# A change to a kernel

A Trainium2 kernel in raw Bass. Each change is traced through the code before it is run; then its result is given, and at the end why.

## The inputs

From the reference program:

~~~python
kernel_name = 'mk_flamingo_gated_d4_seqx_r4_a23e6f'
~~~

The reference program's inputs, by name, type and shape:

~~~text
x: float32 [8, 256, 256]
ctx_1024: float32 [8, 256, 256]
mask_BxS2_bf1: bool [8, 256]
g_xattn: float32 [4]
g_ffn: float32 [4]
L0_ffn_w_gate: float32 [704, 256]
L0_ffn_w_up: float32 [704, 256]
L0_ffn_w_down: float32 [256, 704]
L1_xattn_Wq: float32 [256, 1024]
L1_xattn_Wk: float32 [256, 1024]
L1_xattn_Wv: float32 [256, 1024]
L1_xattn_Wo: float32 [1024, 256]
L1_xattn_bo: float32 [256]
L1_ffn_gate_W: float32 [8, 256]
L1_ffn_w1_e: float32 [8, 256, 1024]
L1_ffn_w3_e: float32 [8, 256, 1024]
L1_ffn_w2_e: float32 [8, 1024, 256]
L1_ffn_w1_s: float32 [8, 256, 128]
L1_ffn_w3_s: float32 [8, 256, 128]
L1_ffn_w2_s: float32 [8, 128, 256]
L2_xattn_W_out: float32 [256, 256]
L2_xattn_b_out: float32 [256]
L2_ffn_w_gate: float32 [768, 256]
L2_ffn_w_up: float32 [768, 256]
L2_ffn_w_down: float32 [256, 768]
L3_ffn_w_gate: float32 [1024, 256]
L3_ffn_w_up: float32 [1024, 256]
L3_ffn_w_down: float32 [256, 1024]
~~~

## The kernel

This version passes the check below. Parts that the changes do not touch are left out, as marked.

~~~python
from contextlib import ExitStack
import concourse.bass as bass
from concourse import mybir
P = 128
F32 = mybir.dt.float32
F32R = mybir.dt.float32r
BF16 = mybir.dt.bfloat16
U32 = mybir.dt.uint32
I32 = mybir.dt.int32
I16 = mybir.dt.int16
U16 = mybir.dt.uint16
U8 = mybir.dt.uint8
# ... lines 13 to 16 left out
TILES = B * S // P
# ... lines 18 to 22 left out
class Chain:
    def __init__(self, sem, per):
        self.sem, self.per = sem, per
    def turn(self, eng, n):
        self.eng, self.n, self.j = eng, n, 0
        return self
    def link(self, ins):
        ins.then_inc(self.sem, 1)
        self.j += 1
        assert self.j <= self.per
        self.eng.wait_ge(self.sem, self.n * self.per + self.j)
# ... lines 34 to 38 left out
    def sem(self, name):
        return self.ctx.enter_context(self.nc.semaphore(name))
# ... lines 41 to 63 left out
    def sem(self, name):
        self.sems.append(self.nc.alloc_semaphore(f"{self.name}_{name}"))
        return self.sems[-1]
# ... lines 67 to 80 left out
def schedule(eng, n, steps):
    most = max(lag for lag, _ in steps)
    def turn(u, par):
        for lag, step in steps:
# ... lines 85 to 100 left out
class Norm:
    def __init__(self, core, st, slots=2):
        self.core, self.nc, self.slots = core, core.nc, slots
# ... lines 104 to 147 left out
    def vector_apply(self, dve, t, par):
        dve.wait_ge(self.rstd_ready, t + 1)
        self.nc.vector.tensor_scalar(self.core.xn[:, t, :], self.core.x[:, t, :], self.mv[:, par, 0:1],
# ... lines 151 to 192 left out
        before = [b + c for b, c in zip(self.base, self.count)]
# ... lines 194 to 208 left out
        core.c_list = nc.dram_tensor("turned_context", [B, P, KD, S], F32, kind="Internal").ap()
        self.c_list = core.c_list
        st = Stage(nc, ctx, "kv")
# ... lines 212 to 282 left out
def stage_fast_attention(nc, core, ins):
# ... lines 284 to 286 left out
    with ExitStack() as ctx:
        first = Norm(core, Stage(nc, ctx, "load"), 4)
        st = Stage(nc, ctx, "fa")
# ... lines 290 to 323 left out
        def _(pe):
# ... lines 325 to 333 left out
            def score(b):
# ... lines 335 to 337 left out
                for ct in range(KD):
                    for h in range(2):
                        last = nc.tensor.matmul(ps_s[:, b % 2, ct, :], core.xn[:, 2 * b + h, ct * P:(ct + 1) * P],
# ... lines 341 to 469 left out
    def __init__(self, nc, st, name, width, once=False):
# ... lines 471 to 530 left out
        st = Stage(nc, ctx, "f4n")
# ... lines 532 to 548 left out
def stage_fp4_ffn(nc, core, ins):
# ... lines 550 to 555 left out
    with ExitStack() as outer:
# ... lines 557 to 561 left out
        with ExitStack() as ctx:
# ... lines 563 to 587 left out
            def _(dve):
# ... lines 589 to 626 left out
                for n in range(2):
                    quant_x.find_max(dve, n, core.xn[:, n, :])
# ... lines 629 to 631 left out
                    quant_x.divide(dve, n, core.xn[:, n, :])
# ... lines 633 to 687 left out
        with ExitStack() as ctx:
# ... lines 689 to 828 left out
            def _(dve):
# ... lines 830 to 839 left out
                quant.find_max(dve, 2, core.xn[:, 2, :])
# ... lines 841 to 843 left out
                quant.divide(dve, 2, core.xn[:, 2, :])
# ... lines 845 to 848 left out
                for t in range(TILES):
# ... lines 850 to 852 left out
                    if more:
                        quant.find_max(dve, n, core.xn[:, n, :])
# ... lines 855 to 865 left out
                    if more:
                        quant.divide(dve, n, core.xn[:, n, :])
# ... lines 868 to 892 left out
def stage_cross_attention(nc, core, ins):
# ... lines 894 to 900 left out
    with ExitStack() as ctx:
        st = Stage(nc, ctx, "ca")
# ... lines 903 to 923 left out
        def walk(scores, fill, turn, weigh):
            fill(0, "x", 0)
            fill(0, "q", 0)
            def between(b, slot):
# ... lines 928 to 930 left out
                if b + 1 < B:
                    if slot == 0:
                        fill(b + 1, "x", 0)
                    elif slot in (3, 5, 8, 10):
                        fill(b + 1, "q", (3, 5, 8, 10).index(slot))
                if b >= 1:
                    if slot in (6, 9):
                        fill(b - 1, "o", slot // 9)
                    elif slot == 11:
# ... lines 940 to 969 left out
        def _(pe):
            wm, wt = Walk(main, pe), Walk(turned, pe)
            xT_bank, q_bank, eT_bank = {}, {}, {}
            def fill(b, kind, n):
# ... lines 974 to 976 left out
                if kind == "x":
                    ps, filled, xT_bank[b] = wm.fill()
                    for kt in range(KD):
                        for h in range(2):
                            last = nc.tensor.transpose(ps[:, (2 * kt + h) * P:(2 * kt + h + 1) * P],
                                                       core.xn[:, 2 * b + h, kt * P:(kt + 1) * P], core.ident[:, :])
                elif kind == "q":
# ... lines 984 to 1083 left out
        def _(dve):
# ... lines 1085 to 1090 left out
            def fill(b, kind, n):
# ... lines 1092 to 1094 left out
                elif kind == "o":
# ... lines 1096 to 1136 left out
                b, p = divmod(g, PAIRS)
                dve.wait_ge(av_done, g + 1)
                nc.vector.tensor_copy(aoT[:, b % 2, p, :], ps_av[g % 2][:, 0:S]).then_inc(ao_ready, 1)
            def first_scores(g):
                scores(g)
                if g == 1:
                    normalise(0)
            walk(first_scores, fill, turn, weigh)
        @block.gpsimd
        def _(pool):
            pool.wait_ge(bias_ready, 1)
            with pool.Fori(0, TILES) as t:
                nc.gpsimd.tensor_tensor(core.x[:, t, :], core.x[:, t, :], bias[:, :], ALU.add).then_inc(bias_added, 1)
            norm.gpsimd_all(pool)
class NextWeights:
    def __init__(self, nc, core, ins, ctx):
        st = Stage(nc, ctx, "nw")
        int_ff, bit_ff = ins["L2_ffn_w_gate"].shape[0], ins["L3_ffn_w_gate"].shape[0]
        self.int_wT, self.int_wdT = st.sb("int_wT", [P, 2, KD, int_ff]), st.sb("int_wdT", [P, int_ff // P, D])
        self.bit_wT = st.sb("bit_wT", [P, 2, KD, bit_ff], BF16)
        self.bit_wdT = st.sb("bit_wdT", [P, bit_ff // P, D], BF16)
        self.bit_scale = st.sb("bit_scale", [P, 3])
        self.x_max = st.sb("x_max", [P, TILES])
        self.local_const, self.local_in = st.sem("local_const"), st.sem("local_in")
class LocalParts:
    DH, RT = 16, 4
    def __init__(self, nc, core, ins, ctx):
        self.nc, self.ins, self.core = nc, ins, core
        st = Stage(nc, ctx, "lp")
        self.const, self.loaded = core.next_weights.local_const, core.next_weights.local_in
        self.wo, self.bias = st.sb("wo", [P, KD, D]), st.sb("bias", [P, D])
        self.ident16 = st.sb("ident16", [P, P], BF16)
        self.masks = st.sb("masks", [P, 2, 4, P], BF16)
        self.own = st.sb("own", [P, 2])
        self.ones = st.sb("ones", [P, 2, 2, self.DH])
    def load(self, sp):
        sp.dma_start(self.wo[:, :, :], self.ins["L2_xattn_W_out"].rearrange("(r p) k -> p r k", p=P)
                     ).then_inc(self.loaded, 16)
        sp.dma_start(self.bias[:, :], self.ins["L2_xattn_b_out"].partition_broadcast(P)).then_inc(self.loaded, 16)
    def gpsimd_constants(self, pool):
        nc, const, RT, DH, W = self.nc, self.const, self.RT, self.DH, 64
        R = P // RT
        own, ones, masks = self.own, self.ones, self.masks
        nc.gpsimd.memset(own[:, :], 1.0).then_inc(const, 1)
        nc.gpsimd.memset(ones[:, :, :, :], 0.0).then_inc(const, 1)
        nc.gpsimd.memset(masks[:, :, :, :], 0.0).then_inc(const, 1)
        pool.wait_ge(const, 3)
        for h in range(2):
            nc.gpsimd.memset(ones[:, h, h, :], 1.0).then_inc(const, 1)
        for r in range(RT):
            part = own[R * r:R * (r + 1), :]
            nc.gpsimd.affine_select(out=part, in_=part, compare_op=ALU.is_ge, fill=0.0, base=0,
                                    pattern=[[-DH, 2]], channel_multiplier=1).then_inc(const, 1)
            pool.wait_ge(const, 6 + 2 * r)
            nc.gpsimd.affine_select(out=part, in_=part, compare_op=ALU.is_ge, fill=0.0, base=DH - 1,
                                    pattern=[[DH, 2]], channel_multiplier=-1).then_inc(const, 1)
        for h in range(2):
            pool.wait_ge(const, 13 + h)
            half = masks[h * W:(h + 1) * W, :, :, :]
            nc.gpsimd.affine_select(out=half, in_=half, compare_op=ALU.is_ge, fill=NEG, base=W,
                                    pattern=[[0, 2], [0, 4], [-1, P]], channel_multiplier=1).then_inc(const, 1)
        pool.wait_ge(const, 15)
        nc.gpsimd.memset(masks[:, 0, 0:KD, 0:W], NEG).then_inc(const, 1)
        nc.gpsimd.tensor_copy(self.ident16[:, :], self.core.ident[:, :]).then_inc(const, 1)
    def wait_constants(self, eng):
        eng.wait_ge(self.const, 17)
def stage_moe(nc, core, ins):
    E = ins["L1_ffn_gate_W"].shape[0]
    F = ins["L1_ffn_w1_e"].shape[2]
    TOP = 2
    NS = ins["L1_ffn_w1_s"].shape[0]
    ALPHA = 0.5
    FT = F // P
    FH = FT // 2
    EARLY = 9
    LATE = TILES - EARLY
    ADDED = (2, 3, 3, 3, 2, 2, 1)
    next_w = core.next_weights
    BLOCK, WMAX = 32, 7.0
    INT_FT = next_w.int_wdT.shape[1]
# ... lines 1217 to 1222 stand in the diff
    y_list = nc.dram_tensor("moe_y_list", [ROWS, D], F32, kind="Internal").ap()
    with ExitStack() as ctx:
        st = Stage(nc, ctx, "me")
        norm = Norm(core, st)
        slot = st.sb("slot", [P, TILES, TOP], U32)
        gate = st.sb("gate", [P, TILES, TOP])
        shared_gate = st.sb("shared_gate", [P, 1])
        table = st.sb("table", [1, E + 1], I32)
        gw = st.sb("gw", [E, D])
        gwT = st.sb("gwT", [P, KD, E])
        xT = st.sb("xT", [P, KD, TILES * P])
        zeros = st.sb("zeros", [P, D])
        logits, shifted = st.sb("logits", [P, TILES, E]), st.sb("shifted", [P, TILES, E])
        top_logit = st.sb("top_logit", [P, TILES])
        ex, total, rtotal = st.sb("ex", [P, TILES, E]), st.sb("total", [P, TILES]), st.sb("rtotal", [P, TILES])
        prob = st.sb("prob", [P, TILES, E])
        best, where = st.sb("best", [P, TILES, 8]), st.sb("where", [P, TILES, 8], U32)
        expert = st.sb("expert", [P, TILES, TOP])
        iota_i, iota_e = st.sb("iota_i", [P, E], I32), st.sb("iota_e", [P, E])
        chosen = st.sb("chosen", [P, TOP, TILES, E])
        both = st.sb("both", [P, TILES, E], BF16)
        before = st.sb("before", [P, P], BF16)
        ones = st.sb("ones", [P, P], BF16)
        ranks, sums = st.sb("ranks", [P, TILES, E]), st.sb("tile_sums", [P, TILES, E])
        scan = st.sb("scan", [P, 5, TILES, E])
        tiles = st.sb("tiles", [P, 4, E])
        starts = st.sb("starts", [P, 5, E + 1])
        place = st.sb("place", [P, 3, TILES, E])
        picked, slot_f = st.sb("chosen_place", [P, TOP, TILES, E]), st.sb("slot_f", [P, TILES, TOP])
        rows = st.sb("rows", [P, BUFS, TOP, D])
        w13s, w2s = st.sb("w13s", [P, 2, KD, F]), st.sb("w2s", [P, FT, D])
        w13, w2 = st.sb("w13", [P, 2, 2, KD, F]), st.sb("w2", [P, 2, FT, D])
        x_tile, x_turned = st.sb("x_tile", [P, D]), st.sb("x_turned", [P, KD, P])
        sg, h = st.sb("sg", [P, 2, FH * P]), st.sb("h", [P, 2, FH, P])
        y = st.sb("y", [P, D])
        pieces = [w13[:, 1, 0, :, :].rearrange("p k f -> p (k f)"), w13[:, 1, 1, :, :].rearrange("p k f -> p (k f)"),
                  w2[:, 1, :, :].rearrange("p k d -> p (k d)")]
        int_w = [piece[:, 0:INT_N] for piece in pieces]
        amax, ws, wr = (st.sb(n, [P, NB]) for n in ("amax", "ws", "wr"))
        ps_g, ps_u = ([st.ps(f"ps_{n}{c}", [P, 512]) for c in range(2)] for n in "gu")
        ps_x, ps_y, ps_l, ps_r = (st.ps(n, [P, 512]) for n in ("ps_x", "ps_y", "ps_l", "ps_r"))
        gw_in, ws_in, w_in = st.sem("gw_in"), st.sem("ws_in"), [st.sem(f"w_in{j}") for j in range(2)]
        const, cleared = st.sem("const"), st.sem("cleared")
# ... lines 1266 to 1272 stand in the diff
        late_gate_ps, late_up_ps, late_silu, late_y_ps, late_y_read = (st.sem(n) for n in (
            "late_gate_ps", "late_up_ps", "late_silu", "late_y_ps", "late_y_read"))
        late_h = [st.sem(f"late_h{c}") for c in range(2)]
        int_in, int_ready = [st.sem(f"int_in{w}") for w in range(3)], st.sem("int_ready")
        next_ps, next_copied = st.sem("next_ps"), st.sem("next_copied")
        y_out, listed_out = st.sem("y_out"), st.sem("listed_out")
        rows_in, adds, x_done = [st.sem(f"rows_in{j}") for j in range(BUFS)], Chain(st.sem("adds"), 1), st.sem("x_done")
        block = ctx.enter_context(nc.Block())
        def int_parts(w):
            if w < 2:
                return [([int_w[w][:, n * D + kt * P:n * D + (kt + 1) * P] for n in range(r0, r0 + 3)],
                         next_w.int_wT[:, w, kt, r0 * P:(r0 + 3) * P])
                        for kt in range(KD) for r0 in range(0, INT_FT, 3)]
            ff = INT_FT * P
            return [([int_w[2][:, n * ff + kt * P:n * ff + (kt + 1) * P] for n in range(2)],
                     next_w.int_wdT[:, kt, :]) for kt in range(INT_FT)]
        next_banks = (ps_l, ps_x)
        sizes = [len(int_parts(w)) for w in range(3)]
        first_part = [sum(sizes[:w]) for w in range(4)]
        def bound(eng, e):
            return eng.value_load(table[0:1, bass.ds(e, 1)], min_val=0 if eng in (nc.sync, nc.tensor) else 1,
                                  max_val=LAST)
        @block.sync
        def _(sp):
            def weights(e, buf):
                sp.dma_start(w13[:, buf, 0, :, :], ins["L1_ffn_w1_e"].rearrange("e (k p) f -> p e k f", p=P)[:, e, :, :]
                             ).then_inc(w_in[buf], 16)
                sp.dma_start(w13[:, buf, 1, :, :], ins["L1_ffn_w3_e"].rearrange("e (k p) f -> p e k f", p=P)[:, e, :, :]
                             ).then_inc(w_in[buf], 16)
                sp.dma_start(w2[:, buf, :, :], ins["L1_ffn_w2_e"].rearrange("e (k p) d -> p e k d", p=P)[:, e, :, :]
                             ).then_inc(w_in[buf], 16)
            x_tiles = x_list.rearrange("(t p) d -> p t d", p=P)
            def load_x(k):
                sp.dma_start(x_tile[:, :], x_tiles[:, k, :]).then_inc(x_in, 16)
            def segment(e, e_next):
                lo, hi = bound(sp, e), bound(sp, e + 1)
                behind = nc.s_assert_within(lo + 1, 1, LAST)
                sp.wait_ge(x_ps, behind)
                load_x(behind)
                if e_next is not None:
                    sp.wait_ge(y_ps, lo + EARLY)
                    weights(*e_next)
                with sp.Fori(behind, hi) as k:
                    sp.wait_ge(x_ps, k + 1)
                    load_x(k + 1)
            sp.dma_start(gw[:, :], ins["L1_ffn_gate_W"]).then_inc(gw_in, 16)
            for n, shared in enumerate(("L1_ffn_w1_s", "L1_ffn_w3_s")):
                for k in range(KD):
                    sp.dma_start(w13s[:, n, k, :].rearrange("p (n f) -> p n f", n=NS),
                                 ins[shared].rearrange("n (k p) f -> p k n f", p=P)[:, k, :, :]).then_inc(ws_in, 16)
            sp.dma_start(w2s[:, :, :], ins["L1_ffn_w2_s"].rearrange("n f d -> f n d")).then_inc(ws_in, 16)
            sp.wait_ge(const, 1)
            sp.dma_start(x_list.rearrange("(t p) d -> p t d", p=P),
                         zeros[:, :].unsqueeze(1).broadcast_to([P, LAST + 1, D])).then_inc(cleared, 16)
            sp.dma_start(y_list[TOP * TILES * P:ROWS, :].rearrange("(t p) d -> p t d", p=P),
                         zeros[:, :].unsqueeze(1).broadcast_to([P, E + 1, D])).then_inc(cleared, 16)
            for w, name in enumerate(("L2_ffn_w_gate", "L2_ffn_w_up", "L2_ffn_w_down")):
                sp.dma_start(int_w[w].rearrange("p (n k) -> p n k", k=ins[name].shape[1]),
                             ins[name].rearrange("(n p) k -> p n k", p=P)).then_inc(int_in[w], 16)
            weights(0, 0)
            core.local.load(sp)
# ... lines 1334 to 1340 stand in the diff
                segment(2 * i + 1, (2 * i + 2, 0))
                segment(2 * i + 2, (2 * i + 3, 1))
            segment(E - 1, None)
            sp.wait_ge(cleared, 32)
        @block.tensor
        def _(pe):
            def gate_up(c, w, x, done):
                for n, ps in ((0, ps_g[c]), (1, ps_u[c])):
                    for j in range(FH):
                        f = (c * FH + j) * P
                        for kt in range(KD):
                            last = nc.tensor.matmul(ps[:, j * P:(j + 1) * P], w[:, n, kt, f:f + P], x[:, kt, :],
                                                    start=(kt == 0), stop=(kt == KD - 1))
                    last.then_inc(done[n], 1)
            def down(c, w):
                for j in range(FH):
                    f = c * FH + j
                    last = nc.tensor.matmul(ps_y[:, 0:D], h[:, c, j, :], w[:, f, :], start=(f == 0), stop=(f == FT - 1))
                return last
            def turn_x(k):
                pe.wait_ge(x_in, 16 * (k + 1))
                for kt in range(KD):
                    last = nc.tensor.transpose(ps_x[:, kt * P:(kt + 1) * P], x_tile[:, kt * P:(kt + 1) * P],
                                               core.ident[:, :])
                last.then_inc(x_ps, 1)
            def early(t):
                for c in range(2):
                    if t >= 1:
                        pe.wait_ge(h_ready[c], t)
                    gate_up(c, w13s, xT[:, :, t * P:(t + 1) * P], (gate_ps, up_ps))
                if t >= 1:
                    pe.wait_ge(y_read, t)
                pe.wait_ge(h_ready[0], t + 1)
                down(0, w2s)
                pe.wait_ge(h_ready[1], t + 1)
                down(1, w2s).then_inc(y_ps, 1)
            def listed(k, buf):
                pe.wait_ge(x_ready, k + 1)
                for c in range(2):
                    pe.wait_ge(h_ready[c], k + EARLY)
                    gate_up(c, w13[:, buf, :, :, :], x_turned, (gate_ps, up_ps))
                pe.wait_ge(y_read, k + EARLY)
                pe.wait_ge(h_ready[0], k + (EARLY + 1))
                down(0, w2[:, buf, :, :])
                turn_x(k + 1)
                pe.wait_ge(h_ready[1], k + (EARLY + 1))
                down(1, w2[:, buf, :, :]).then_inc(y_ps, 1)
            def late(i):
                for c in range(2):
                    if i >= 1:
                        pe.wait_ge(late_h[c], i)
                    t = EARLY + i
                    gate_up(c, w13s, xT[:, :, t * P:(t + 1) * P], (late_gate_ps, late_up_ps))
                if i >= 1:
                    pe.wait_ge(late_y_read, i)
                pe.wait_ge(late_h[0], i + 1)
                down(0, w2s)
                pe.wait_ge(late_h[1], i + 1)
                down(1, w2s).then_inc(late_y_ps, 1)
            def segment(e, buf, arrived):
                lo, hi = bound(pe, e), bound(pe, e + 1)
                with pe.Fori(lo, hi) as k:
                    pe.wait_ge(w_in[buf], arrived)
                    listed(k, buf)
            def turn_int(w):
                pe.wait_ge(int_ready, w + 1)
                for g, (blocks, _) in enumerate(int_parts(w), first_part[w]):
                    if g >= 2:
                        pe.wait_ge(next_copied, g - 1)
                    for j, src in enumerate(blocks):
                        last = nc.tensor.transpose(next_banks[g % 2][:, j * P:(j + 1) * P], src, core.ident[:, :])
                    last.then_inc(next_ps, 1)
            banks = (ps_g[0], ps_g[1], ps_u[0], ps_u[1])
            for n in range(TILES // 2):
                if n >= 4:
                    pe.wait_ge(xT_ready, n - 3)
                for kt in range(KD):
                    for m in range(2):
                        last = nc.tensor.transpose(banks[n % 4][:, (2 * kt + m) * P:(2 * kt + m + 1) * P],
                                                   core.xn[:, 2 * n + m, kt * P:(kt + 1) * P], core.ident[:, :])
# ... lines 1421 to 1508 left out
        def _(dve):
# ... lines 1510 to 1533 left out
            def add_rows(t):
# ... lines 1535 to 1537 left out
                dve.wait_ge(rows_in[t % BUFS], 16 * TOP * (t // BUFS + 1))
# ... lines 1539 to 1545 left out
            link = steps.turn(dve, 0).link
# ... lines 1547 to 1575 left out
            def choose_experts():
# ... lines 1577 to 1586 left out
                link(nc.vector.tensor_scalar(gate[:, :, :], best[:, :, 0:TOP], core.tg[:, 5:6], 1.0 - ALPHA,
                                             ALU.mult, ALU.mult))
                link(nc.vector.tensor_copy(expert[:, :, :], where[:, :, 0:TOP]))
                for j in range(TOP):
# ... lines 1591 to 1593 left out
                                        ).then_inc(both_ready, 1)
            def scan_counts():
                dve.wait_ge(counts_ps, 1)
                link(nc.vector.tensor_copy(ranks[:, :, :].rearrange("p t e -> p (t e)"), ps_r[:, 0:TILES * E]))
                link(nc.vector.tensor_copy(sums[:, :, :].rearrange("p t e -> p (t e)"), ps_r[:, TILES * E:2 * TILES * E]))
                link(nc.vector.tensor_copy(scan[:, 0, :, :], sums[:, :, :]))
                for k in range(4):
                    d = 1 << k
                    link(nc.vector.tensor_copy(scan[:, k + 1, 0:d, :], scan[:, k, 0:d, :]))
                    link(nc.vector.tensor_tensor(scan[:, k + 1, d:TILES, :], scan[:, k, d:TILES, :],
                                                 scan[:, k, 0:TILES - d, :], ALU.add))
            def place_tokens():
                counts = scan[:, 4, TILES - 1, :]
                link(nc.vector.tensor_scalar(tiles[:, 0, :], counts, 1.0 / P, (P - 1) / (2.0 * P), ALU.mult, ALU.add))
                link(nc.vector.tensor_scalar(tiles[:, 1, :], tiles[:, 0, :], MAGIC, None, ALU.add))
                link(nc.vector.tensor_scalar(tiles[:, 2, :], tiles[:, 1, :], MAGIC, 1.0, ALU.subtract, ALU.max))
                link(nc.vector.memset(starts[:, 0, 0:1], 0.0))
                link(nc.vector.tensor_copy(starts[:, 0, 1:E + 1], tiles[:, 2, :]))
                for k in range(4):
                    d = 1 << k
                    link(nc.vector.tensor_copy(starts[:, k + 1, 0:d], starts[:, k, 0:d]))
                    link(nc.vector.tensor_tensor(starts[:, k + 1, d:E + 1], starts[:, k, d:E + 1],
                                                 starts[:, k, 0:E + 1 - d], ALU.add))
                first = starts[:, 4, :]
                link(nc.vector.tensor_copy(table[:, :], first[0:1, :]))
                link(nc.vector.tensor_tensor(place[:, 0, :, :], scan[:, 4, :, :], sums[:, :, :], ALU.subtract))
                link(nc.vector.tensor_tensor(place[:, 1, :, :], place[:, 0, :, :], ranks[:, :, :], ALU.add))
                link(nc.vector.scalar_tensor_tensor(place[:, 2, :, :], first[:, 0:E].unsqueeze(1).broadcast_to([P, TILES, E]),
                                                    float(P), place[:, 1, :, :], ALU.mult, ALU.add))
                for j in range(TOP):
                    link(nc.vector.tensor_tensor(picked[:, j, :, :], chosen[:, j, :, :], place[:, 2, :, :], ALU.mult))
                    link(nc.vector.tensor_reduce(slot_f[:, :, j], picked[:, j, :, :], AX.X, ALU.add))
                nc.vector.tensor_copy(slot[:, :, :], slot_f[:, :, :]).then_inc(slots_ready, 1)
            shift_logits()
            early(0)
            choose_experts()
            early(1)
            early(2)
            scan_counts()
            early(3)
            place_tokens()
            def divide_and_round(w):
                int_divide(w)
                int_round(w)
            int_max(0)
            early(4, lambda: int_scale(0), lambda: divide_and_round(0))
            int_multiply(0)
            int_max(1)
            early(5, lambda: int_scale(1), lambda: divide_and_round(1))
            int_multiply(1)
            int_max(2)
            early(6, lambda: int_scale(2), lambda: divide_and_round(2))
            int_multiply(2)
            early(7)
            early(8)
            end = bound(dve, E)
            listed(0)
            with dve.Fori(1, end) as k:
                listed(k)
            core.vector_wait(dve, y_out, 16 * end)
            core.vector_inc(listed_out)
            t = 0
            for i in range(LATE):
                for c in range(2):
                    multiply(c, 2 * i + c + 1, late_silu, late_up_ps, late_h)
                add_shared(EARLY + i, late_y_ps, i + 1, late_y_read)
                for _ in range(ADDED[i]):
                    add_rows(t)
                    t += 1
            norm.vector_apply(dve, TILES - 1, (TILES - 1) % 2)
        @block.gpsimd
        def _(pool):
            nc.gpsimd.memset(zeros[:, :], 0.0).then_inc(const, 1)
            nc.gpsimd.memset(ones[:, :], 1.0).then_inc(const, 1)
            nc.gpsimd.memset(before[:, :], 0.0).then_inc(const, 1)
            nc.gpsimd.iota(iota_i[:, :], pattern=[[1, E]], base=0, channel_multiplier=0).then_inc(const, 1)
            pool.wait_ge(const, 4)
            nc.gpsimd.affine_select(out=before[:, :], in_=before[:, :], compare_op=ALU.is_ge, fill=1.0,
                                    base=0, pattern=[[-1, P]], channel_multiplier=1).then_inc(const, 1)
            core.local.gpsimd_constants(pool)
# ... lines 1674 to 1689 stand in the diff
                        in_offset=bass.IndirectOffsetOnAxis(ap=slot[:, t, j:j + 1], axis=0)
                    ).then_inc(rows_in[t % BUFS], 16)
            for t in range(TILES - BUFS, TILES):
                norm.gpsimd_rstd(pool, t, t % 2)
                if t == TILES - 4:
                    pool.drain()
def stage_local_attention(nc, core, ins):
    HEADS, W = 16, 64
    DH = D // HEADS
    PAIRS = HEADS // 2
    RT = 4
    R = P // RT
    NU = 2
    UNITS = S // W
    STEPS = NU * B
    SCALE = DH ** -0.5
    tg = core.tg[:, 2:3]
    with ExitStack() as ctx:
        st = Stage(nc, ctx, "la")
        norm = Norm(core, st)
        lp = core.local
        wo, bias, ident16, masks, own, ones = lp.wo, lp.bias, lp.ident16, lp.masks, lp.own, lp.ones
        woT = st.sb("woT", [P, KD, D])
        xT = st.sb("xT", [P, 2, KD, S])
        qd = st.sb("qd", [P, 2, KD, NU, 2 * W])
        kT = st.sb("kT", [P, 2, KD, W + S])
        vn = st.sb("vn", [P, 2, UNITS, D])
        vz = st.sb("vz", [P, 2, UNITS, PAIRS, 4, DH])
        mx = st.sb("mx", [P, 2, RT, 4])
        e, eT = st.sb("e", [P, 2, RT, 4, P]), st.sb("eT", [P, 2, RT, 4, P])
        rsum = st.sb("rsum", [P, NU * KD * W])
        aoT = st.sb("aoT", [P, 2, KD, S])
        scores, turned, av, misc = Banks(st, "scores", RT), Banks(st, "turned", 2), Banks(st, "av", 1), Banks(st, "misc", 1)
        k_edge, vn_edge, vz_clear = st.sem("k_edge"), st.sem("vn_edge"), st.sem("vz_clear")
        bias_ready, bias_added = st.sem("bias_ready"), st.sem("bias_added")
        k_in, vn_in = [[st.sem(f"{n}{j}") for j in range(2)] for n in ("k_in", "vn_in")]
        q_half, q_ready, vz_ready = st.sem("q_half"), st.sem("q_ready"), st.sem("vz_ready")
        max_done = st.sem("max_done")
        recip, x_done = st.sem("recip"), st.sem("x_done")
        block = ctx.enter_context(nc.Block())
        SETS = (range(0, RT // 2), range(RT // 2, RT))
        def walk(prep_x, weights, score, turn, weigh, final, finish):
            prep_x(0)
            weights()
            score(0, 0)
            for n in range(STEPS + 1):
                b, u = divmod(n, NU)
                if n < STEPS:
                    score(n, 1)
                    turn(n, 0)
                if n + 1 < STEPS:
                    score(n + 1, 0)
                if u == 0 and b + 1 < B:
                    prep_x(b + 1)
                if n >= 1:
                    weigh(n - 1)
                if n < STEPS:
                    turn(n, 1)
                if u == 1 and b >= 1:
                    final(b - 1)
                if u == 0 and b >= 2:
                    finish(b - 2)
            final(B - 1)
            finish(B - 1)
        def nothing(*_):
            pass
        @block.sync
        def _(sp):
            ctx_d = ins["ctx_1024"]
            def load(b):
                if b >= 2:
                    sp.wait_ge(scores.filled[RT - 1], NU * (b - 1))
                sp.dma_start(kT[:, b % 2, :, W:W + S], core.c_list[b, :, :, :]).then_inc(k_in[b % 2], 16)
                if b == 0:
                    sp.wait_ge(vn_edge, 1)
                elif b >= 2:
                    sp.wait_ge(vz_ready, b - 1)
                sp.dma_start(vn[W:P, b % 2, 0, :], ctx_d[b, 0:W, :]).then_inc(vn_in[b % 2], 16)
                for nb in range(1, UNITS):
                    sp.dma_start(vn[:, b % 2, nb, :], ctx_d[b, W * (nb - 1):W * (nb + 1), :]).then_inc(vn_in[b % 2], 16)
# ... lines 1770 to 1772 left out
        def _(pe):
# ... lines 1774 to 1783 left out
            def prep(b):
                ps, filled, _ = wm.fill()
                for kt in range(KD):
                    for h in range(2):
                        last = nc.tensor.transpose(ps[:, kt * S + h * P:kt * S + (h + 1) * P],
                                                   core.xn[:, 2 * b + h, kt * P:(kt + 1) * P], core.ident[:, :])
                last.then_inc(filled, 1)
            def score(n, half):
                b, u = divmod(n, NU)
                pe.wait_ge(q_ready, n + 1)
                if n == 0 and half == 0:
                    lp.wait_constants(pe)
                    pe.wait_ge(k_edge, 1)
                if u == 0 and half == 0:
                    pe.wait_ge(k_in[b % 2], 16 * (b // 2 + 1))
                banks = [(r, ws.fill()) for r in SETS[half]]
# ... lines 1800 to 1811 left out
            def turn(n, half):
                for r in SETS[half]:
# ... lines 1814 to 1848 left out
        def _(act):
# ... lines 1850 to 1860 left out
            def exponents(n, half):
                for r in SETS[half]:
# ... lines 1863 to 1867 left out
            def turn(n, half):
                if half == 0 and n >= 2:
                    act.wait_ge(av.filled[0], n - 1)
                for r in SETS[half]:
# ... lines 1872 to 1891 left out
        def _(dve):
# ... lines 1893 to 1898 left out
            def score(n, half):
                for r in SETS[half]:
# ... lines 1901 to 1903 left out
            def weigh(n):
                b, u = divmod(n, NU)
                ps, empty = wa.drain()
                half = NU * KD * W
                nc.vector.reciprocal(rsum[:, :], ps[:, half:2 * half]).then_inc(recip, 1)
                dve.wait_ge(recip, n + 1)
                nc.vector.tensor_tensor(
                    aoT[:, b % 2, :, P * u:P * (u + 1)].rearrange("p k (n q) -> p n k q", n=NU),
                    ps[:, 0:half].rearrange("p (n k q) -> p n k q", n=NU, k=KD),
# ... lines 1913 to 1921 left out
            def finish(b):
                for h in range(2):
                    norm.vector_apply(dve, 2 * b + h, h)
                for t in (2 * b, 2 * b + 1):
                    dve.wait_ge(norm.done, t + 1)
                    nc.vector.tensor_reduce(core.next_weights.x_max[:, t:t + 1], core.xn[:, t, :], AX.X, ALU.max,
# ... lines 1928 to 1930 left out
        def _(pool):
# ... lines 1932 to 1965 left out
            def score(n, half):
                if n % NU == 0 and half == 0:
# ... lines 1968 to 1987 left out
def int_gate_first(nc, core, ins, wT, scal, magic, gate, up, tern):
# ... lines 1989 to 1998 left out
    with ExitStack() as ctx:
        st = Stage(nc, ctx, "ig")
# ... lines 2001 to 2012 left out
        xT = core.xn
# ... lines 2014 to 2021 left out
        summed, reduced, clipped, bits = st.sem("summed"), st.sem("reduced"), st.sem("clipped"), Chain(st.sem("bits"), 8)
# ... lines 2023 to 2027 left out
        ends = Chain(st.sem("ends"), 20)
# ... lines 2029 to 2155 left out
        def _(dve):
# ... lines 2157 to 2167 left out
            def quant(t):
                nc.vector.tensor_scalar(xr[:, t % 2, :], core.xn[:, t, :], scal[:, 1:2], MAGIC, ALU.mult, ALU.add
# ... lines 2170 to 2287 left out
        st = Stage(nc, ctx, "id")
# ... lines 2289 to 2374 left out
def scan_products(nc, core, ins, gd, band, p0, gm, gb, first_in, LR, TB, TG):
    NG = S // TG
    RING = B
    with ExitStack() as ctx:
        st = Stage(nc, ctx, "sp")
# ... lines 2380 to 2415 left out
        def _(pe):
            def turn(b):
                if b >= 2:
                    pe.wait_ge(xT_ready, b - 1)
                for kt in range(KD):
                    for h in range(2):
                        last = nc.tensor.transpose(ps_x[:, b % 2, kt, h * P:(h + 1) * P],
                                                   core.xn[:, 2 * b + h, kt * P:(kt + 1) * P], core.ident[:, :])
# ... lines 2424 to 2473 left out
def scan_steps(nc, core, gd, band, p0, gm, gb, first_in, y_all, LR, TB, TG):
# ... lines 2475 to 2480 left out
    with ExitStack() as ctx:
        st = Stage(nc, ctx, "ss")
# ... lines 2483 to 2637 left out
        def _(pe):
# ... lines 2639 to 2661 left out
            for m in range(SENT):
# ... lines 2663 to 2679 left out
                elif g != 2 and share:
# ... lines 2681 to 2697 left out
def stage_tail(nc, core, ins, y_all):
# ... lines 2699 to 2705 left out
    with ExitStack() as ctx:
        st = Stage(nc, ctx, "bt")
# ... lines 2708 to 2749 left out
        def _(pe):
            def turn_y(t):
                b, half = divmod(t, 2)
# ... lines 2753 to 2756 left out
                for h in range(KD):
                    last = nc.tensor.transpose(ps_yo[:, h * P:(h + 1) * P],
                                               y_all[:, h, b, half * P:(half + 1) * P], core.ident[:, :])
# ... lines 2760 to 2810 left out
        def _(act):
            nc.scalar.preload_act_table(ACT.Silu)
            act.wait_ge(const, 5)
            def scale_x(t):
# ... lines 2815 to 2818 left out
                nc.scalar.activation(xa[:, t % 2, :], core.xn[:, t, :], ACT.Identity, scale=x127[:, t:t + 1],
# ... lines 2820 to 2857 left out
        def _(dve):
# ... lines 2859 to 2870 left out
            def x_range(t):
                dve.wait_ge(norm.done, t + 1)
                nc.vector.tensor_reduce(xmax[:, t:t + 1], core.xn[:, t, :], AX.X, ALU.max, apply_absolute_value=True
# ... lines 2874 to 2951 left out
def build(nc, ins, out):
    with ExitStack() as ctx:
        core = Core(nc, ctx)
        core.out = out
        core.x = core.sb("x_res", [P, TILES, D])
        core.xn = core.sb("x_norm", [P, TILES, D])
        core.ident = core.sb("ident", [P, P])
        core.minus_half = core.sb("minus_half", [P, 1])
        core.eps = core.sb("eps", [P, 1])
        core.carrier = core.sb("carrier", [P, CARRIERS])
        core.tg = core.sb("tanh_g", [P, 8])
# ... lines 2963 to 2998 left out
~~~

## The check

Each version is built for the chip and then run in the instruction-level simulator with its race detector on. The run must end, and the outputs must be finite and agree with the reference within bounds. A version can fail by a data race, a semaphore race, a deadlock, NaN or inf, wrong values, a read of memory that it has not written, or a refusal by the build. The simulator fills memory that was never written with NaN and refuses most reads of bytes that still belong to an earlier tile.

## Change 1, to the kernel above

~~~diff
--- before.py
+++ after.py
@@ -1217,6 +1217,7 @@
     INT_N = INT_FT * D
     NB = INT_N // BLOCK
     BUFS = 6
+    AHEAD = 2
     LAST = TOP * TILES + E
     ROWS = (LAST + 1) * P
     x_list = nc.dram_tensor("moe_x_list", [ROWS, D], F32, kind="Internal").ap()
@@ -1266,7 +1267,7 @@
         gw_ps, gw_ready, turned, xT_ready = (st.sem(n) for n in ("gw_ps", "gw_ready", "turned", "xT_ready"))
         logits_ps, shifted_ready, exp_done = (st.sem(n) for n in ("logits_ps", "shifted_ready", "exp_done"))
         both_ready, counts_ps, slots_ready = (st.sem(n) for n in ("both_ready", "counts_ps", "slots_ready"))
-        scattered, steps = st.sem("scattered"), Chain(st.sem("steps"), 200)
+        scattered, steps = [st.sem(f"scattered{j}") for j in range(AHEAD)], Chain(st.sem("steps"), 200)
         x_in, x_ps, x_ready = st.sem("x_in"), st.sem("x_ps"), st.sem("x_ready")
         gate_ps, up_ps, silu_done, y_ps, y_read = (st.sem(n) for n in ("gate_ps", "up_ps", "silu_done", "y_ps", "y_read"))
         h_ready = [st.sem(f"h_ready{c}") for c in range(2)]
@@ -1334,7 +1335,8 @@
             sp.wait_ge(next_ps, first_part[3])
             weights(1, 1)
             sp.wait_ge(slots_ready, 1)
-            sp.wait_ge(scattered, 16 * TILES * TOP)
+            for half in scattered:
+                sp.wait_ge(half, 16 * TILES * TOP // AHEAD)
             load_x(0)
             segment(0, None)
             with sp.Fori(0, E // 2 - 1) as i:
@@ -1674,16 +1676,21 @@
             pool.wait_ge(cleared, 32)
             pool.wait_ge(slots_ready, 1)
             for t in range(TILES):
+                if t >= AHEAD:
+                    pool.wait_ge(scattered[t % AHEAD], 16 * TOP * (t // AHEAD))
                 for j in range(TOP):
                     nc.gpsimd.indirect_dma_start(
                         out=x_list, out_offset=bass.IndirectOffsetOnAxis(ap=slot[:, t, j:j + 1], axis=0),
-                        in_=core.xn[:, t, :], in_offset=None).then_inc(scattered, 16)
-            pool.wait_ge(scattered, 16 * TILES * TOP)
+                        in_=core.xn[:, t, :], in_offset=None).then_inc(scattered[t % AHEAD], 16)
+            for half in scattered:
+                pool.wait_ge(half, 16 * TILES * TOP // AHEAD)
             pool.wait_ge(listed_out, 1)
             for t in range(TILES):
                 if t >= BUFS:
                     norm.gpsimd_rstd(pool, t - BUFS, (t - BUFS) % 2)
                     pool.wait_ge(x_done, t - BUFS + 1)
+                elif t >= AHEAD:
+                    pool.wait_ge(rows_in[t - AHEAD], 16 * TOP)
                 for j in range(TOP):
                     nc.gpsimd.indirect_dma_start(
                         out=rows[:, t % BUFS, j, :], out_offset=None, in_=y_list,
~~~

### Trace

**Step 1. The diff, hunk by hunk.**
- Hunk 1 adds the Python constant `AHEAD = 2` beside `BUFS = 6`.
- Hunk 2 turns `scattered` from one semaphore into a list of two, `scattered0` and `scattered1`. The `steps` chain keeps its definition.
- Hunk 3: the sync queue waits for both list members at `16 * TILES * TOP // AHEAD` instead of one at `16 * TILES * TOP`.
- Hunk 4a: the scatter loop on gpsimd gains a wait on `scattered[t % AHEAD]` from `t = 2`, and increments that member.
- Hunk 4b: after the loop gpsimd waits for both members.
- Hunk 4c: the gather loop gains, for `2 <= t < 6`, a wait on `rows_in[t - AHEAD]` at `16 * TOP`.
- No buffer, PSUM bank, tile shape or slice changes.

**Step 2. Constants.** `EARLY = 9` and `LATE = TILES - EARLY`. `ADDED = (2, 3, 3, 3, 2, 2, 1)` has seven entries summing to 16, and it is indexed by `i` in `range(LATE)`. The printed counts fit TILES = 16 and LATE = 7. TOP is 2. Sixteen is even, so each parity gets eight tiles.

**Step 3. Scatter totals.** Each scatter adds 16 to `scattered[t % 2]`, and each tile issues two, which makes 32 per tile. Tiles 0, 2, ..., 14 bring member 0 to 8 * 32 = 256. Tiles 1, 3, ..., 15 bring member 1 to 256. The final waits ask for 16 * 16 * 2 // 2 = 256 on each. Both are reached exactly, and neither can pass before its eight tiles have landed.

**Step 4. Trips of the scatter loop.**
- t = 0 and 1: no wait; each member has 32 on its way.
- t = 2: waits `scattered[0] >= 16 * 2 * 1 = 32`; only tile 0 has been issued on member 0, so this is its full total.
- t = 3: waits `scattered[1] >= 32`, tile 1's total.
- t = 8: waits `scattered[0] >= 128`; tiles 0, 2, 4, 6 give 4 * 32 = 128.
- t = 15: waits `scattered[1] >= 16 * 2 * 7 = 224`; tiles 1, 3, ..., 13 are seven tiles, 224.

Each wait stands before the same tile's own scatters and asks only for the total of earlier tiles on that member, so it never needs an increment that gpsimd has yet to issue.

**Step 5. Could different increments meet one of these waits?** The Trainium skill's DMA page warns that two transfers in flight on one semaphore can fill each other's count early, because each transfer climbs in parts as its engines finish. Two scatters of one tile do share a member. The threshold is the sum of everything issued on that member so far, however, so partial counts from one scatter cannot stand in for the other. The next pair on the member goes out only after the wait. With two parities the tiles in flight use separate members. The sync queue has only one threshold per member, the final 256, so intermediate values do not concern it.

**Step 6. Does a wait on gpsimd close a cycle?** Scatters start after `cleared` at 32 and `slots_ready` at 1, both unchanged. Their source is `core.xn[:, t, :]` and their index is `slot[:, t, j:j + 1]`; neither is produced later by an engine that waits for gpsimd. A scatter once issued needs nothing more from the kernel, so gpsimd stalls only for its transfers. The sync queue waits for both members before `load_x(0)`; the listed tiles then follow, and only afterwards comes `core.vector_inc(listed_out)`. gpsimd reaches `pool.wait_ge(listed_out, 1)` having completed the scatter waits. The order is a line, not a ring.

**Step 7. Reads of `x_list` and later writes of `xn`.** The sync queue loads `x_list` rows only after 256 and 256, which together cover the same 32 scatters as the old 512. `norm.vector_apply` later overwrites `core.xn`, which the scatters read. gpsimd issues gathers after both final waits, the Vector engine waits on `rows_in` before adding, and the norm comes after the adds. The scatter reads are therefore finished first.

**Step 8. Gather loop.**
- t = 0 and 1: neither branch, as `t >= AHEAD` is false.
- t = 2: waits `rows_in[0] >= 32`; tile 0 gave two times 16.
- t = 5: waits `rows_in[3] >= 32`; tile 3 was issued two trips earlier.
- t = 6: takes the first branch, with `gpsimd_rstd(pool, 0, 0)` and `x_done >= 1`, as before.
- t = 15: first branch again, with tile 9.

The indices 0 to 3 lie inside the six members. Is it possible that tile 6's increments on `rows_in[0]` satisfy the wait at t = 2? Tile 6 is issued later in the same program order, so at that moment only tile 0's pair exists.

**Step 9. The Vector engine's side of `rows_in`.** Its line is `dve.wait_ge(rows_in[t % BUFS], 16 * TOP * (t // BUFS + 1))`, 32 for tile 0 and 64 for tile 6. gpsimd gives tile 6 its gathers only after `x_done` for tile 0, which the adds precede. The extra waits read the semaphore without changing it, so these thresholds stand. Tiles 4 and 5 are not waited for by gpsimd in the new branch, but `add_rows` waits for them. Slot reuse of `rows[:, t % BUFS, ...]` is still governed by `x_done`.

**Step 10. Names and build.** `AHEAD` is set in the function before the list comprehension and the engine functions use it. The loop name `half` appears in two engine functions and collides with nothing printed there. Every printed use of `scattered` is either indexed or iterated; parts of the tensor, scalar and vector functions are left out, and no use there can be judged. One more semaphore joins roughly fifty named in this stage; the NeuronCore has 256, of which some are reserved, and stages and core also hold some in unseen lines. Freeing at stage end is unseen too, but all increments on both members are awaited by gpsimd.

**Step 11. Weighing.** The change only adds waits and splits a count, and every threshold equals the total issued before it. The riskiest new access is the partial wait on a member shared by two scatters; `16 * TOP * (t // AHEAD)` closes it by asking for all that was issued. No fault was found, so the forecast is a pass.

Verdict before the run: it passes the check (chance of passing: 95 in 100).

### Result

The version passed the check. It also gave the right result on a Trainium2 chip.

## Why change 1 passed

A near version failed with a semaphore race:

~~~text
SemaphoreRace: Pool (I-9436) waits for semaphore $123 me_scattered >= 32, which can be met by Pool (I-9424) (incremented it to 16), Pool (I-9427) (incremented it to 32) and also by Pool (I-9430) (incremented it to 48), Pool (I-9433) (incremented it to 64): on hardware the wait may pass after either.
~~~

From that version to this one:

~~~diff
--- before.py
+++ after.py
@@ -1268,5 +1268,5 @@
         logits_ps, shifted_ready, exp_done = (st.sem(n) for n in ("logits_ps", "shifted_ready", "exp_done"))
         both_ready, counts_ps, slots_ready = (st.sem(n) for n in ("both_ready", "counts_ps", "slots_ready"))
-        scattered, steps = st.sem("scattered"), Chain(st.sem("steps"), 200)
+        scattered, steps = [st.sem(f"scattered{j}") for j in range(AHEAD)], Chain(st.sem("steps"), 200)
         x_in, x_ps, x_ready = st.sem("x_in"), st.sem("x_ps"), st.sem("x_ready")
         gate_ps, up_ps, silu_done, y_ps, y_read = (st.sem(n) for n in ("gate_ps", "up_ps", "silu_done", "y_ps", "y_read"))
@@ -1336,5 +1336,6 @@
             weights(1, 1)
             sp.wait_ge(slots_ready, 1)
-            sp.wait_ge(scattered, 16 * TILES * TOP)
+            for half in scattered:
+                sp.wait_ge(half, 16 * TILES * TOP // AHEAD)
             load_x(0)
             segment(0, None)
@@ -1677,10 +1678,11 @@
             for t in range(TILES):
                 if t >= AHEAD:
-                    pool.wait_ge(scattered, 16 * TOP * (t - AHEAD + 1))
+                    pool.wait_ge(scattered[t % AHEAD], 16 * TOP * (t // AHEAD))
                 for j in range(TOP):
                     nc.gpsimd.indirect_dma_start(
                         out=x_list, out_offset=bass.IndirectOffsetOnAxis(ap=slot[:, t, j:j + 1], axis=0),
-                        in_=core.xn[:, t, :], in_offset=None).then_inc(scattered, 16)
-            pool.wait_ge(scattered, 16 * TILES * TOP)
+                        in_=core.xn[:, t, :], in_offset=None).then_inc(scattered[t % AHEAD], 16)
+            for half in scattered:
+                pool.wait_ge(half, 16 * TILES * TOP // AHEAD)
             pool.wait_ge(listed_out, 1)
             for t in range(TILES):
~~~

The riskiest place is the new mid-loop wait in the scatter loop, because it asks for a partial count while later scatters are in flight. In the passing version it reads `pool.wait_ge(scattered[t % AHEAD], 16 * TOP * (t // AHEAD))`. At t = 2 that is `scattered[0] >= 32`, and only tile 0's two scatters have been issued on that member; tile 1's 32 go to `scattered[1]`. Every such wait asks for all that was issued on its member, so no other increments can meet it.

The near version kept one `scattered` and waited for `16 * TOP * (t - AHEAD + 1)`, which is 32 at t = 2, while tiles 0 and 1 had together issued 64. The message shows this: the wait for 32 "can be met by" the increments to 16 and 32, and also by those to 48 and 64. The four ids are likely the scatters of tiles 0 and 1 in order.

The rule stands in the message and in the Trainium skill's DMA page: a transfer's sixteen increments arrive as its engines finish, so with several in flight on one semaphore a partial count does not say whose data landed. The page asks for one semaphore per in-flight slot. The chip run of the passing version was correct; no chip run of the near version is shown.

The trace in hindsight. Steps 4 and 5 decided it: they ran the thresholds 32, 32, 128 and 224 and showed each equal to everything issued on its member. Recounted, tile 8 waits for 16 * 2 * 4 = 128 and tile 15 for 16 * 2 * 7 = 224, and both finals are 256. Step 5's point that two scatters sharing a member are harmless at their full sum is what the pass bears out.

Step 2 inferred TILES = 16 from `ADDED` rather than a printed value. Step 10 left unseen uses of `scattered` and the semaphore supply open; the pass settles that the version builds and runs.

To carry over. When a wait for a partial DMA count is added to a loop that keeps several transfers in flight, check that the threshold equals everything issued so far on that semaphore, apart from increments ordered after the counted ones; if later transfers not so ordered are already out on it, wait for the total of all that is out or give each in-flight slot its own.
